# Edge-conditioned graph message passing with residual and layer normalisation

A Trainium2 kernel in raw Bass, and a series of changes to it. Each change is traced through the code, then its result is given.

The kernel first multiplies the node features by the upper half of `Wn1` into a DRAM table, splits `edge_weight` into three bf16 parts, and finds the span of destination nodes of each 512-edge group. `main_loop` then runs 208 groups in 26 turns of eight as a software pipeline: the Tensor, Scalar and Vector engines build the edge features, while the Pool queue gathers table rows into the eight places of `gathered`. Each group's hidden rows are added into `sums` by a one-hot matmul over a 64-node window, and `more_windows` handles wider spans. A final pass applies `Wn2` and `bn2`, adds twice `x`, and normalises each row. Hand-placed semaphores alone order the engines and the DMAs.

## The reference

~~~python
import numpy as np
import jax
import jax.numpy as jnp
def _softmax(x, axis=-1):
    return jax.nn.softmax(x, axis=axis)
def _gelu(x):
    return jax.nn.gelu(x, approximate=True)
def _silu(x):
    return jax.nn.silu(x)
def _sigmoid(x):
    return jax.nn.sigmoid(x)
def _layernorm(x, axis=-1, eps=1e-05):
    m = jnp.mean(x, axis=axis, keepdims=True)
    v = jnp.var(x, axis=axis, keepdims=True)
    return (x - m) / jnp.sqrt(v + eps)
def _scatter_add(tgt, idx, src, axis=0):
    return tgt.at[idx].add(src)
def _segment_sum(src, seg, n):
    return jax.ops.segment_sum(src, seg, n)
kernel_name = 'mk_gnn_resnorm_d1_gnn_r8_602edb'
def setup_inputs(seed: int=0):
    np.random.seed(seed)
    _w = jnp.asarray
    def _rec_inputs():
        import jax
        import jax.numpy as jnp
        _gk = jax.random.key(seed)
        x = -0.0003713 + 1 * jax.random.normal(jax.random.fold_in(_gk, 1), (6250, 128), jnp.float32)
        _s = jax.random.randint(jax.random.fold_in(_gk, 2), (50000,), 0, 6250, jnp.int32)
        _d = jax.random.randint(jax.random.fold_in(_gk, 3), (50000,), 0, 6250, jnp.int32)
        _loop = jnp.arange(6250, dtype=jnp.int32)
        src = jnp.concatenate([_s, _d, _loop])
        dst = jnp.concatenate([_d, _s, _loop])
        _o = jnp.argsort(dst, stable=True)
        src = src[_o]
        dst = dst[_o]
        edge_attr_64 = 0.000102155 + 1.00015 * jax.random.normal(jax.random.fold_in(_gk, 11), (106250, 64), jnp.float32)
        edge_weight = jax.random.uniform(jax.random.fold_in(_gk, 13), (106250,), jnp.float32, 0.0, 0.999999)
        return (x, src, dst, edge_attr_64, edge_weight)
    x, src, dst, edge_attr_64, edge_weight = _rec_inputs()
    def _L0_gnn_setup():
        import jax, jax.numpy as jnp
        import numpy as np
        N_NODES = 12500
        N_EDGES = 62500
        IN_CH = 128
        EDGE_CH = 64
        def _glorot(key, shape):
            fan_in, fan_out = (shape[0], shape[1])
            lim = (6.0 / (fan_in + fan_out)) ** 0.5
            return jax.random.uniform(key, shape, jnp.float32, -lim, lim)
        key = jax.random.key(seed)
        ks = jax.random.split(key, 14)
        x = jax.random.normal(ks[0], (N_NODES, IN_CH), jnp.float32)
        edge_index = jax.random.randint(ks[1], (2, N_EDGES), 0, N_NODES, jnp.int64)
        edge_attr = jax.random.normal(ks[2], (N_EDGES, EDGE_CH), jnp.float32)
        timestamps = jax.random.uniform(ks[3], (N_EDGES,), jnp.float32)
        We1 = _glorot(ks[4], (EDGE_CH, 2 * EDGE_CH))
        be1 = jnp.zeros((2 * EDGE_CH,), jnp.float32)
        We2 = _glorot(ks[5], (2 * EDGE_CH, IN_CH))
        be2 = jnp.zeros((IN_CH,), jnp.float32)
        Wt = _glorot(ks[6], (1, IN_CH))
        bt = jnp.zeros((IN_CH,), jnp.float32)
        Wn1 = _glorot(ks[7], (2 * IN_CH, IN_CH))
        bn1 = jnp.zeros((IN_CH,), jnp.float32)
        Wn2 = _glorot(ks[8], (IN_CH, IN_CH))
        bn2 = jnp.zeros((IN_CH,), jnp.float32)
        return {'x': x, 'edge_index': edge_index, 'edge_attr': edge_attr, 'timestamps': timestamps, 'We1': We1, 'be1': be1, 'We2': We2, 'be2': be2, 'Wt': Wt, 'bt': bt, 'Wn1': Wn1, 'bn1': bn1, 'Wn2': Wn2, 'bn2': bn2}
    _L0_gnn_all = _L0_gnn_setup()
    _L0_gnn_in = {k: v for k, v in _L0_gnn_all.items() if k in ('We1', 'be1', 'We2', 'be2', 'Wt', 'bt', 'Wn1', 'bn1', 'Wn2', 'bn2')}
    del _L0_gnn_all
    return {'x': x, 'src': src, 'dst': dst, 'edge_attr_64': edge_attr_64, 'edge_weight': edge_weight, 'L0_gnn_We1': _L0_gnn_in['We1'], 'L0_gnn_be1': _L0_gnn_in['be1'], 'L0_gnn_We2': _L0_gnn_in['We2'], 'L0_gnn_be2': _L0_gnn_in['be2'], 'L0_gnn_Wt': _L0_gnn_in['Wt'], 'L0_gnn_bt': _L0_gnn_in['bt'], 'L0_gnn_Wn1': _L0_gnn_in['Wn1'], 'L0_gnn_bn1': _L0_gnn_in['bn1'], 'L0_gnn_Wn2': _L0_gnn_in['Wn2'], 'L0_gnn_bn2': _L0_gnn_in['bn2']}
def reference(x, src, dst, edge_attr_64, edge_weight, L0_gnn_We1, L0_gnn_be1, L0_gnn_We2, L0_gnn_be2, L0_gnn_Wt, L0_gnn_bt, L0_gnn_Wn1, L0_gnn_bn1, L0_gnn_Wn2, L0_gnn_bn2):
    import jax
    import jax.numpy as jnp
    def _L0_gnn_ref(x, edge_index, edge_attr, timestamps, We1, be1, We2, be2, Wt, bt, Wn1, bn1, Wn2, bn2):
        import jax, jax.numpy as jnp
        import numpy as np
        N_NODES = 12500
        N_EDGES = 62500
        IN_CH = 128
        EDGE_CH = 64
        def _glorot(key, shape):
            fan_in, fan_out = (shape[0], shape[1])
            lim = (6.0 / (fan_in + fan_out)) ** 0.5
            return jax.random.uniform(key, shape, jnp.float32, -lim, lim)
        ts = timestamps[:, None]
        ef = jax.nn.relu(edge_attr @ We1 + be1) @ We2 + be2
        tw = jax.nn.sigmoid(ts @ Wt + bt)
        ef = ef * tw
        row, col = (edge_index[0], edge_index[1])
        combined = jnp.concatenate([x[row], ef], axis=1)
        msg = jax.nn.relu(combined @ Wn1 + bn1) @ Wn2 + bn2
        out = jax.ops.segment_sum(msg, col, num_segments=x.shape[0])
        return out + x
    edge_index = jnp.stack([src, dst])
    x = _layernorm(x + _L0_gnn_ref(x, edge_index, edge_attr_64, edge_weight, L0_gnn_We1, L0_gnn_be1, L0_gnn_We2, L0_gnn_be2, L0_gnn_Wt, L0_gnn_bt, L0_gnn_Wn1, L0_gnn_bn1, L0_gnn_Wn2, L0_gnn_bn2), axis=-1)
    return x
_drawn_inputs = setup_inputs
def setup_inputs(seed=0):
    import zlib
    import numpy as np
    out = dict(_drawn_inputs(seed))
    spreads = {'L0_gnn_be1': (0.0, 0.1),
     'L0_gnn_be2': (0.0, 0.1),
     'L0_gnn_bt': (0.0, 0.678),
     'L0_gnn_bn1': (0.0, 0.1),
     'L0_gnn_bn2': (0.0, 0.1)}
    factors = {'edge_weight': 8.0, 'L0_gnn_Wt': 7.903}
    for name, (base, spread) in spreads.items():
        noise = np.random.default_rng([zlib.crc32(name.encode()), seed]).standard_normal(out[name].shape)
        drawn = base * np.exp(spread * noise) if base else spread * noise
        out[name] = jnp.asarray(drawn.astype(out[name].dtype))
    for name, factor in factors.items():
        out[name] = (out[name] * factor).astype(out[name].dtype)
    return out
~~~

## The kernel

This version passes the check below.

~~~python
from contextlib import ExitStack
import concourse.bass as bass
from concourse import mybir
ALU = mybir.AluOpType
ACT = mybir.ActivationFunctionType
AX_X = mybir.AxisListType.X
F32 = mybir.dt.float32
BF16 = mybir.dt.bfloat16
I32 = mybir.dt.int32
DVE_ENGINE = mybir.EngineType.DVE
PE_ENGINE = mybir.EngineType.PE
P = 128
TILES = 4
GE = TILES * P
N_WEIGHTS = 11
SG = 4
SE = SG * GE
W = 64
EPS = 1e-5
NT = 125
BT = 4
XCH = 10
PARTS = 3
ORDER = [0, 2, 1, 3]
def gnn_kernel(nc, x, src, dst, edge_attr, edge_weight, We1, be1, We2, be2, Wt, bt, Wn1, bn1, Wn2, bn2, out):
    N, C = x.shape
    E, F = edge_attr.shape
    SUPERS = 1 + E // SE
    G = SUPERS * SG
    SHARED = SUPERS * SE - E
    BODY = 2 * SG
    TURNS = SUPERS // 2
    ROWS = [P, G - P]
    NTILES = N // NT
    BLOCKS = [(t, min(BT, NTILES - t)) for t in range(0, NTILES, BT)]
    CHUNKS = NTILES // XCH
    assert C == P and F == 64 and E % SE and SUPERS % 2 == 0 and P < G <= 2 * P
    assert N % NT == 0 and NTILES % XCH == 0 and 0 < SHARED <= GE
    table = nc.dram_tensor("node_table", (N, C), F32).ap()
    t_parts = nc.dram_tensor("t_parts", (PARTS, G, GE), BF16).ap()
    spans_dram = nc.dram_tensor("spans_dram", (G, 2), I32).ap()
    with ExitStack() as ctx:
        def sb(name, shape, dt=F32):
            return ctx.enter_context(nc.sbuf_tensor(name, shape, dt))
        def psum(name, shape):
            return ctx.enter_context(nc.psum_tensor(name, shape, F32))
        def sem(name):
            return ctx.enter_context(nc.semaphore(name))
        ident = sb("ident", [P, P])
        ones_parts = sb("ones_parts", [PARTS, P], BF16)
        node_ids = sb("node_ids", [P, N + W])
        we1 = sb("we1", [P, C])
        we2 = sb("we2", [P, C])
        wn1 = sb("wn1", [P, 2, C])
        wn2 = sb("wn2", [P, C])
        be1_c, be2_c, wt_c, bt_c = (sb(n, [P, 1]) for n in ("be1_c", "be2_c", "wt_c", "bt_c"))
        bn1_all = sb("bn1_all", [P, C])
        bn2_all = sb("bn2_all", [P, C])
        x_sb = sb("x_sb", [NT, NTILES, C])
        table_sb = sb("table_sb", [NT, 3, BT, C])
        sums = sb("sums", [P, N + W])
        counts = sb("counts", [P, N + W])
        stats = sb("stats", [NT, NTILES, 6])
        mean_var = sb("mean_var", [NT, NTILES, 2])
        std, rstd, shift = (sb(n, [NT, NTILES]) for n in ("std", "rstd", "shift"))
        eps_c = sb("eps_c", [P, 1])
        src_rows = sb("src_rows", [P, 2, GE], I32)
        dst_rows = sb("dst_rows", [P, 2, GE], I32)
        t_split = sb("t_split", [P, 2, PARTS, GE], BF16)
        span_f = sb("span_f", [P, 2, 2])
        span_i = sb("span_i", [P, 2, 2], I32)
        src_e = sb("src_e", [P, G + BODY, TILES])
        dst_e = sb("dst_e", [P, G, TILES])
        spans = sb("spans", [1, G, 2], I32)
        widths = sb("widths", [1, G])
        widest = sb("widest", [1, SUPERS], I32)
        ea = [sb(f"ea{i}", [P, SG, TILES * F]) for i in range(2)]
        tp = [sb(f"tp{i}", [PARTS, SG, GE], BF16) for i in range(2)]
        idx = [sb(f"idx{i}", [P, SG * TILES], I32) for i in range(2)]
        eaT = sb("eaT", [P, 2, 2, P])
        h1 = sb("h1", [P, 2, 2, GE // 2])
        tw = sb("tw", [P, 2, GE])
        efw = sb("efw", [P, 2, GE])
        gathered = sb("gathered", [P, BODY, GE])
        pre = sb("pre", [P, 2, GE])
        h = sb("h", [P, BODY, GE])
        onehot = sb("onehot", [P, 2, TILES, W])
        onehot_more = sb("onehot_more", [P, TILES, W])
        hits = sb("hits", [P, 2, W])
        hits_more = sb("hits_more", [P, W])
        ids_f = h[:, 0:4, :].rearrange("p (a b) e -> p a b e", a=2)
        t_left = h[:, 4:6, :]
        t_rows = h[:, 6:8, :]
        xT = efw[:, :, :].rearrange("p b (t n) -> p b t n", t=BT)
        psT = psum("psT", [P, 2, P])
        psH = psum("psH", [P, 2, 512])
        psB = psum("psB", [P, GE])
        psE = psum("psE", [P, GE])
        psM = psum("psM", [P, GE])
        psA = psum("psA", [P, 512])
        psX = psum("psX", [P, 512])
        banks = [psE, psM]
        weights_in, src_in, dst_in, t_in = (sem(n) for n in ("weights_in", "src_in", "dst_in", "t_in"))
        x_in = [sem(f"x_in{i}") for i in range(CHUNKS)]
        table_out = [sem(f"table_out{i}") for i in range(3)]
        t_out, span_out, spans_in = sem("t_out"), sem("span_out"), sem("spans_in")
        edges_in = [sem(f"edges_in{i}") for i in range(2)]
        gather_in = [sem(f"gather_in{i}") for i in range(BODY)]
        y_out = sem("y_out")
        ident_ready, ones_ready, node_ids_ready, tables_zero = (
            sem(n) for n in ("ident_ready", "ones_ready", "node_ids_ready", "tables_zero"))
        xT_ps, xT_ready, table_ps, table_ready = (sem(n) for n in ("xT_ps", "xT_ready", "table_ps", "table_ready"))
        src_cast, dst_cast, dst_masked = sem("src_cast"), sem("dst_cast"), sem("dst_masked")
        ids_ps, src_e_ready, dst_e_ready = sem("ids_ps"), sem("src_e_ready"), sem("dst_e_ready")
        split_step, span_found, span_ready, spans_ready = (
            sem(n) for n in ("split_step", "span_found", "span_ready", "spans_ready"))
        idx_ready = sem("idx_ready")
        eaT_ps, eaT_ready, h1_ps, h1_ready = (sem(n) for n in ("eaT_ps", "eaT_ready", "h1_ps", "h1_ready"))
        t_ps, tw_ready, ef_ps, efw_ready = (sem(n) for n in ("t_ps", "tw_ready", "ef_ps", "efw_ready"))
        msg_ps, pre_ready, h_ready = (sem(n) for n in ("msg_ps", "pre_ready", "h_ready"))
        onehot_ready, hits_ready, counts_added = (sem(n) for n in ("onehot_ready", "hits_ready", "counts_added"))
        sum_ps, sums_added = sem("sum_ps"), sem("sums_added")
        more_onehot, more_hits, more_counted, more_sum, more_added = (
            sem(n) for n in ("more_onehot", "more_hits", "more_counted", "more_sum", "more_added"))
        y_ps, y_ready, stats_ready, moments_ready = (sem(n) for n in ("y_ps", "y_ready", "stats_ready", "moments_ready"))
        std_ready, rstd_ready, shift_ready, y_done = (sem(n) for n in ("std_ready", "rstd_ready", "shift_ready", "y_done"))
        block = ctx.enter_context(nc.Block())
        x_tiles = x.rearrange("(t n) c -> n t c", n=NT)
        out_tiles = out.rearrange("(t n) c -> n t c", n=NT)
        table_tiles = table.rearrange("(t n) c -> n t c", n=NT)
        def wait(eng, semaphore, value):
            if not (isinstance(value, int) and value <= 0):
                eng.wait_ge(semaphore, value)
        def live(i, k, lag):
            return not isinstance(i, int) or (k >= lag if i == 0 else k < lag)
        def main_loop(eng, step, depth):
            for k in range(BODY):
                step(0, k)
            with eng.Fori(1, TURNS) as i:
                for k in range(BODY):
                    step(i, k)
            for k in range(depth):
                step(TURNS, k)
        def span_of(engine, g):
            return (nc.values_load(spans[0:1, bass.ds(g, 1), 0], engines=(engine,), min_val=0, max_val=N - 1),
                    nc.values_load(spans[0:1, bass.ds(g, 1), 1], engines=(engine,), min_val=0, max_val=N - 1))
        def least_of(engine, g):
            return nc.values_load(spans[0:1, bass.ds(g, 1), 0], engines=(engine,), min_val=0, max_val=N - 1)
        def by_group(a):
            return [a[E - SE:E].rearrange("(g e) -> g e", e=GE),
                    a[0:(P - SG) * GE].rearrange("(g e) -> g e", e=GE),
                    a[(P - SG) * GE:(G - SG) * GE].rearrange("(g e) -> g e", e=GE)]
        @block.sync
        def _(sp):
            def load_rows(tile, a, landed):
                last, first, second = by_group(a)
                sp.dma_start(tile[0:SG, 0, :], last).then_inc(landed, 16)
                sp.dma_start(tile[SG:P, 0, :], first).then_inc(landed, 16)
                sp.dma_start(tile[0:ROWS[1], 1, :], second).then_inc(landed, 16)
            load_rows(src_rows, src, src_in)
            for c in range(CHUNKS):
                sp.dma_start(x_sb[:, c * XCH:(c + 1) * XCH, :],
                             x_tiles[:, c * XCH:(c + 1) * XCH, :]).then_inc(x_in[c], 16)
                if c == 0:
                    load_rows(dst_rows, dst, dst_in)
                if c == 1:
                    load_rows(t_rows, edge_weight, t_in)
            sp.wait_ge(span_ready, 2)
            for b in range(2):
                sp.dma_start(spans_dram[b * P:b * P + ROWS[b], :], span_i[0:ROWS[b], b, :]).then_inc(span_out, 16)
            sp.wait_ge(span_out, 32)
            sp.dma_start(spans[:, :, :], spans_dram.rearrange("(a g) k -> a g k", a=1)).then_inc(spans_in, 16)
            sp.wait_ge(split_step, 12)
            for b in range(2):
                sp.dma_start(t_parts[:, b * P:b * P + ROWS[b], :].rearrange("k g e -> g k e"),
                             t_split[0:ROWS[b], b, :, :]).then_inc(t_out, 16)
            def load_super(m, slot, start):
                if not isinstance(m, int):
                    sp.wait_ge(eaT_ps, (m - 1) * SG)
                    sp.wait_ge(t_ps, (m - 1) * SG)
                sp.dma_start(ea[slot][:, :, :],
                             edge_attr[bass.ds(start, SE), :].rearrange("(g p j) f -> p g (j f)", p=P, j=TILES))\
                    .then_inc(edges_in[slot], 16)
                if isinstance(m, int) and m == 0:
                    sp.wait_ge(t_out, 32)
                sp.dma_start(tp[slot][:, :, :], t_parts[:, bass.ds(m * SG, SG), :]).then_inc(edges_in[slot], 16)
            load_super(0, 0, E - SE)
            load_super(1, 1, 0)
            with sp.Fori(1, TURNS) as i:
                load_super(i * 2, 0, i * (2 * SE) - SE)
                load_super(i * 2 + 1, 1, i * (2 * SE))
            for c in range(CHUNKS):
                sp.wait_ge(y_done, (c + 1) * XCH)
                sp.dma_start(out_tiles[:, c * XCH:(c + 1) * XCH, :],
                             x_sb[:, c * XCH:(c + 1) * XCH, :]).then_inc(y_out, 16)
            sp.wait_ge(y_out, 16 * CHUNKS)
        @block.gpsimd
        def _(pool):
            pool.memset(ident[:, :], 0.0).then_inc(ident_ready, 1)
            pool.wait_ge(ident_ready, 1)
            pool.affine_select(out=ident[:, :], in_=ident[:, :], compare_op=ALU.not_equal, fill=1.0,
                               base=0, pattern=[[-1, P]], channel_multiplier=1).then_inc(ident_ready, 1)
            pool.memset(ones_parts[:, :], 1.0).then_inc(ones_ready, 1)
            pool.memset(eps_c[:, :], EPS).then_inc(ones_ready, 1)
            pool.iota(node_ids[:, :], pattern=[[1, N + W]], base=0, channel_multiplier=0,
                      allow_small_or_imprecise_dtypes=True).then_inc(node_ids_ready, 1)
            pool.memset(sums[:, :], 0.0).then_inc(tables_zero, 1)
            pool.memset(counts[:, :], 0.0).then_inc(tables_zero, 1)
            for r in range(3):
                pool.wait_ge(table_out[r], 16 * len(BLOCKS[r::3]))
            def gather_super(m, slot):
                pool.wait_ge(idx_ready, m + 1)
                pool.nop(nofuse=True)
                for q in range(SG):
                    place = slot * SG + q
                    if not isinstance(m, int):
                        pool.wait_ge(pre_ready, (m - 2) * SG + (q + 1))
                        pool.nop(nofuse=True)
                    for t in range(TILES):
                        n = q * TILES + t
                        pool.indirect_dma_start(
                            gathered[:, place, t * C:(t + 1) * C], None, table,
                            bass.IndirectOffsetOnAxis(idx[slot][:, n:n + 1], 0)).then_inc(gather_in[place], 16)
            gather_super(0, 0)
            gather_super(1, 1)
            with pool.Fori(1, TURNS) as i:
                gather_super(i * 2, 0)
                gather_super(i * 2 + 1, 1)
        @block.scalar
        def _(act):
            col, row = "(c a) -> c a", "(a c) -> a c"
            loads = [(wn1[:, :, :], Wn1.rearrange("(a k) c -> k a c", k=P)),
                     (bn1_all[:, :], bn1.rearrange(row, a=1).to_broadcast([P, C])),
                     (we1[0:F, :], We1), (we1[F:2 * F, :], We1), (we2[:, :], We2),
                     (be1_c[:, :], be1.rearrange(col, a=1)), (be2_c[:, :], be2.rearrange(col, a=1)),
                     (bt_c[:, :], bt.rearrange(col, a=1)), (wt_c[:, :], Wt.rearrange("a c -> c a")),
                     (wn2[:, :], Wn2), (bn2_all[:, :], bn2.rearrange(row, a=1).to_broadcast([P, C]))]
            assert len(loads) == N_WEIGHTS
            for to, of in loads:
                act.dma_start(to, of).then_inc(weights_in, 16)
            def store_table(b):
                t0, n = BLOCKS[b]
                act.wait_ge(table_ready, b + 1)
                act.dma_start(table_tiles[:, t0:t0 + n, :], table_sb[:, b % 3, 0:n, :])\
                    .then_inc(table_out[b % 3], 16)
            for b, (t0, n) in enumerate(BLOCKS):
                act.wait_ge(xT_ps, b + 1)
                if b >= 2:
                    act.wait_ge(table_ps, b - 1)
                nc.scalar.activation(xT[:, b % 2, 0:n, 0:NT],
                                     psH[:, b % 2, :].rearrange("p (t n) -> p t n", t=BT)[:, 0:n, 0:NT],
                                     ACT.Copy).then_inc(xT_ready, 1)
                if b >= 1:
                    store_table(b - 1)
            store_table(len(BLOCKS) - 1)
            act.wait_ge(weights_in, 16 * N_WEIGHTS)
            def step(i, k):
                if live(i, k, 0) and not (isinstance(i, int) and i == TURNS):
                    g = i * BODY + k
                    act.wait_ge(eaT_ps, g + 1)
                    wait(act, h1_ps, g - 1)
                    nc.scalar.activation(eaT[:, k % 2, :, :], psT[:, :, :], ACT.Copy).then_inc(eaT_ready, 1)
                if live(i, k, 1):
                    g = i * BODY + (k - 1)
                    act.wait_ge(h1_ps, g + 1)
                    wait(act, ef_ps, g - 1)
                    nc.scalar.activation(h1[:, (k - 1) % 2, :, :], psH[:, :, 0:GE // 2], ACT.Relu,
                                         bias=be1_c[:, :]).then_inc(h1_ready, 1)
                    act.wait_ge(t_ps, g + 1)
                    wait(act, efw_ready, g - 1)
                    nc.scalar.activation(tw[:, (k - 1) % 2, :], psB[:, :], ACT.Sigmoid, bias=bt_c[:, :],
                                         scale=wt_c[:, :]).then_inc(tw_ready, 1)
                if live(i, k, 3):
                    g = i * BODY + (k - 3)
                    act.wait_ge(pre_ready, g + 1)
                    if (k - 3) % SG == 0:
                        wait(act, sum_ps, g - SG)
                    nc.scalar.activation(h[:, (k - 3) % BODY, :], pre[:, (k - 3) % 2, :], ACT.Relu).then_inc(h_ready, 1)
            act.wait_ge(split_step, 12)
            act.wait_ge(ids_ps, 4)
            main_loop(act, step, 3)
            def normalize(b):
                t0, n = BLOCKS[b]
                act.wait_ge(shift_ready, b + 1)
                for t in range(t0, t0 + n):
                    nc.scalar.activation(x_sb[:, t, :], x_sb[:, t, :], ACT.Identity, bias=shift[:, t:t + 1],
                                         scale=rstd[:, t:t + 1]).then_inc(y_done, 1)
            act.wait_ge(ones_ready, 2)
            for b, (t0, n) in enumerate(BLOCKS):
                act.wait_ge(moments_ready, (t0 + n))
                nc.scalar.activation(std[:, t0:t0 + n], mean_var[:, t0:t0 + n, 1], ACT.Sqrt,
                                     bias=eps_c[0:NT, :]).then_inc(std_ready, 1)
                if b >= 1:
                    normalize(b - 1)
            normalize(len(BLOCKS) - 1)
        @block.tensor
        def _(pe):
            def transpose_ids(a, b, bank):
                rows = ids_f[0:ROWS[b], a, b, :].rearrange("g (p j) -> g j p", j=TILES)
                for q, j in enumerate(ORDER):
                    mm = nc.tensor.transpose(bank[:, q * P:q * P + ROWS[b]], rows[:, j, :],
                                             ident[0:ROWS[b], 0:ROWS[b]])
                mm.then_inc(ids_ps, 1)
            pe.wait_ge(ident_ready, 2)
            pe.wait_ge(src_cast, 2)
            transpose_ids(0, 0, psX)
            transpose_ids(0, 1, psA)
            def transpose_x(b):
                t0, n = BLOCKS[b]
                for c in range(t0 // XCH, (t0 + n - 1) // XCH + 1):
                    pe.wait_ge(x_in[c], 16)
                if b >= 2:
                    pe.wait_ge(xT_ready, b - 1)
                for q in range(n):
                    mm = nc.tensor.transpose(psH[:, b % 2, q * P:q * P + NT], x_sb[:, t0 + q, :], ident[0:NT, 0:NT])
                mm.then_inc(xT_ps, 1)
            def multiply_x(b):
                t0, n = BLOCKS[b]
                pe.wait_ge(xT_ready, b + 1)
                if b >= 2:
                    pe.wait_ge(table_ready, b - 1)
                for q in range(n):
                    mm = nc.tensor.matmul(banks[b % 2][0:NT, q * P:(q + 1) * P], xT[:, b % 2, q, 0:NT], wn1[:, 0, :],
                                          start=True, stop=True)
                mm.then_inc(table_ps, 1)
            transpose_x(0)
            pe.wait_ge(weights_in, 16 * N_WEIGHTS)
            for b in range(len(BLOCKS)):
                if b + 1 < len(BLOCKS):
                    transpose_x(b + 1)
                multiply_x(b)
            pe.wait_ge(dst_masked, 1)
            for b, bank in enumerate((psX, psA)):
                pe.wait_ge(src_e_ready, b + 1)
                transpose_ids(1, b, bank)
            windows = pe.alloc_register("pe_windows")
            pe.reg_mov(windows, 0)
            def more_windows(m, g, place):
                wide = nc.values_load(widest[0:1, bass.ds(m, 1)], engines=(PE_ENGINE,), min_val=0, max_val=N - 1)
                with pe.If(wide >= W):
                    wait(pe, sums_added, g)
                    for q in range(SG):
                        lo, hi = span_of(PE_ENGINE, m * SG + q)
                        with pe.If(hi - lo >= W):
                            with pe.Fori(lo + W, hi + 1, W):
                                pe.reg_add(windows, windows, 1)
                                n = pe.snap(windows, min_val=1)
                                pe.wait_ge(more_onehot, n)
                                for t in range(TILES):
                                    mm = nc.tensor.matmul(psA[:, 0:W], h[:, place + q, t * C:(t + 1) * C],
                                                          onehot_more[:, t, :], start=(t == 0), stop=(t == TILES - 1))
                                mm.then_inc(more_sum, 1)
                                pe.wait_ge(more_added, n)
            def step(i, k):
                if live(i, k, 0) and not (isinstance(i, int) and i == TURNS):
                    g = i * BODY + k
                    if k % SG == 0:
                        pe.wait_ge(edges_in[k // SG], i * 32 + 32)
                    wait(pe, eaT_ready, g)
                    for a in range(2):
                        mm = nc.tensor.transpose(psT[:, a, :], ea[k // SG][:, k % SG, a * P:(a + 1) * P], ident[:, :])
                    mm.then_inc(eaT_ps, 1)
                if live(i, k, 1):
                    g = i * BODY + (k - 1)
                    pe.wait_ge(eaT_ready, g + 1)
                    wait(pe, h1_ready, g)
                    for a in range(2):
                        mm = nc.tensor.matmul(psH[:, a, 0:GE // 2], we1[a * F:(a + 1) * F, :],
                                              eaT[a * F:(a + 1) * F, (k - 1) % 2, :, :], start=True, stop=True)
                    mm.then_inc(h1_ps, 1)
                    wait(pe, tw_ready, g)
                    nc.tensor.matmul(psB[:, :], ones_parts[:, :], tp[(k - 1) // SG % 2][:, (k - 1) % SG, :],
                                     start=True, stop=True).then_inc(t_ps, 1)
                if live(i, k, 2):
                    g = i * BODY + (k - 2)
                    pe.wait_ge(h1_ready, g + 1)
                    wait(pe, efw_ready, g)
                    nc.tensor.matmul(psE[:, :], we2[:, :], h1[:, (k - 2) % 2, :, :], start=True, stop=True)\
                        .then_inc(ef_ps, 1)
                if live(i, k, 3):
                    g = i * BODY + (k - 3)
                    pe.wait_ge(efw_ready, g + 1)
                    wait(pe, pre_ready, g)
                    for t in range(TILES):
                        mm = nc.tensor.matmul(psM[:, t * P:(t + 1) * P], efw[:, (k - 3) % 2, t * P:(t + 1) * P],
                                              wn1[:, 1, :], start=True, stop=True)
                    mm.then_inc(msg_ps, 1)
                if live(i, k, 4):
                    g = i * BODY + (k - 4)
                    pe.wait_ge(h_ready, g + 1)
                    if k % SG == SG - 1:
                        more_windows(i * 2 + (k - 4) // SG, g, (k - 4) // SG % 2 * SG)
                    pe.wait_ge(onehot_ready, g + 1)
                    wait(pe, sums_added, g)
                    for t in range(TILES):
                        mm = nc.tensor.matmul(psA[:, 0:W], h[:, (k - 4) % BODY, t * C:(t + 1) * C],
                                              onehot[:, (k - 4) % 2, t, :], start=(t == 0), stop=(t == TILES - 1))
                    mm.then_inc(sum_ps, 1)
            pe.wait_ge(dst_e_ready, 2)
            pe.wait_ge(table_ready, len(BLOCKS))
            pe.wait_ge(spans_ready, 2)
            pe.wait_ge(ones_ready, 1)
            main_loop(pe, step, 4)
            pe.wait_ge(sums_added, G)
            pe.wait_ge(counts_added, G)
            for b, (t0, n) in enumerate(BLOCKS):
                if b >= 2:
                    pe.wait_ge(y_ready, b - 1)
                for q in range(n):
                    at = slice((t0 + q) * NT, (t0 + q + 1) * NT)
                    rows = banks[b % 2][0:NT, q * P:(q + 1) * P]
                    nc.tensor.matmul(rows, sums[:, at], wn2[:, :], start=True, stop=False)
                    mm = nc.tensor.matmul(rows, counts[:, at], bn2_all[:, :], start=False, stop=True)
                mm.then_inc(y_ps, 1)
        @block.vector
        def _(dve):
            for a, rows, landed, cast in ((0, src_rows, src_in, src_cast), (1, dst_rows, dst_in, dst_cast)):
                dve.wait_ge(landed, 48)
                for b in range(2):
                    nc.vector.tensor_copy(ids_f[0:ROWS[b], a, b, :], rows[0:ROWS[b], b, :]).then_inc(cast, 1)
            nc.vector.memset(src_e[:, G:G + BODY, :], 0.0)
            def spread(ids, b, bank, ready):
                nc.vector.tensor_copy(ids[:, b * P:b * P + ROWS[b], :].rearrange("p g q -> p q g"),
                                      bank[:, :].rearrange("p (q g) -> p q g", q=TILES)[:, :, 0:ROWS[b]])\
                    .then_inc(ready, 1)
            def stage_indices(m, slot):
                nc.vector.tensor_copy(idx[slot][:, :], src_e[:, bass.ds(m * SG, SG), :].rearrange("p g q -> p (g q)"))\
                    .then_inc(idx_ready, 1)
            for b, bank in enumerate((psX, psA)):
                dve.wait_ge(ids_ps, b + 1)
                spread(src_e, b, bank, src_e_ready)
            dve.wait_ge(src_e_ready, 2)
            stage_indices(0, 0)
            stage_indices(1, 1)
            dve.wait_ge(dst_cast, 2)
            for b in range(2):
                for n, op in enumerate((ALU.min, ALU.max)):
                    nc.vector.tensor_reduce(span_f[0:ROWS[b], b, n:n + 1], ids_f[0:ROWS[b], 1, b, :], AX_X, op)\
                        .then_inc(span_found, 1)
            dve.wait_ge(span_found, 4)
            for b in range(2):
                nc.vector.tensor_copy(span_i[0:ROWS[b], b, :], span_f[0:ROWS[b], b, :]).then_inc(span_ready, 1)
            nc.vector.memset(ids_f[0:1, 1, 0, 0:SHARED], -1.0).then_inc(dst_masked, 1)
            dve.wait_ge(t_in, 48)
            def split_t(s):
                b, part = s % 2, s // 2
                R = ROWS[b]
                left = t_left[0:R, b, :]
                if s >= 2:
                    dve.wait_ge(split_step, s - 1)
                if part == 0:
                    ins = nc.vector.tensor_copy(
                        left.rearrange("g (o i p) -> g o i p", o=2, i=2),
                        t_rows[0:R, b, :].rearrange("g (p i o) -> g o i p", i=2, o=2))
                elif part % 2:
                    ins = nc.vector.tensor_copy(t_split[0:R, b, part // 2, :], left)
                else:
                    ins = nc.vector.tensor_tensor(left, left, t_split[0:R, b, part // 2 - 1, :], ALU.subtract)
                ins.then_inc(split_step, 1)
            dve.wait_ge(weights_in, 16 * N_WEIGHTS)
            for b, (t0, n) in enumerate(BLOCKS):
                if b < 12:
                    split_t(b)
                dve.wait_ge(table_ps, b + 1)
                if b >= 3:
                    dve.wait_ge(table_out[b % 3], b // 3 * 16)
                nc.vector.tensor_tensor(table_sb[:, b % 3, 0:n, :],
                                        banks[b % 2][0:NT, 0:n * C].rearrange("p (t c) -> p t c", c=C),
                                        bn1_all[0:NT, :].rearrange("p (a c) -> p a c", a=1).to_broadcast([NT, n, C]),
                                        ALU.add).then_inc(table_ready, 1)
            for b, bank in enumerate((psX, psA)):
                dve.wait_ge(ids_ps, b + 3)
                spread(dst_e, b, bank, dst_e_ready)
            dve.wait_ge(spans_in, 16)
            nc.vector.tensor_tensor(widths[:, :], spans[:, :, 1], spans[:, :, 0], ALU.subtract).then_inc(spans_ready, 1)
            dve.wait_ge(spans_ready, 1)
            nc.vector.tensor_reduce(widest[:, :], widths[:, :].rearrange("a (m g) -> a m g", g=SG), AX_X, ALU.max)\
                .then_inc(spans_ready, 1)
            dve.wait_ge(dst_e_ready, 2)
            dve.wait_ge(node_ids_ready, 1)
            dve.wait_ge(tables_zero, 2)
            dve.wait_ge(spans_ready, 2)
            windows = dve.alloc_register("dve_windows")
            dve.reg_mov(windows, 0)
            def find_hits(to, lo, g):
                return nc.vector.tensor_tensor(
                    to, node_ids[:, bass.ds(lo, W)].rearrange("p (a w) -> p a w", a=1).to_broadcast([P, TILES, W]),
                    dst_e[:, bass.ds(g, 1), :].rearrange("p a t -> p (a t)").rearrange("p (t a) -> p t a", a=1)
                    .to_broadcast([P, TILES, W]), ALU.is_equal)
            def add_tiles(to, hot):
                return nc.vector.tensor_reduce(to, hot.rearrange("p t w -> p w t"), AX_X, ALU.add)
            def add_at(to, lo, what):
                at = to[:, bass.ds(lo, W)]
                return nc.vector.tensor_tensor(at, at, what, ALU.add)
            def more_windows(m, g, counted):
                wide = nc.values_load(widest[0:1, bass.ds(m, 1)], engines=(DVE_ENGINE,), min_val=0, max_val=N - 1)
                with dve.If(wide >= W):
                    wait(dve, sums_added, g)
                    wait(dve, counts_added, counted)
                    for q in range(SG):
                        lo, hi = span_of(DVE_ENGINE, m * SG + q)
                        with dve.If(hi - lo >= W):
                            with dve.Fori(lo + W, hi + 1, W) as at:
                                dve.reg_add(windows, windows, 1)
                                n = dve.snap(windows, min_val=1)
                                find_hits(onehot_more[:, :, :], at, m * SG + q).then_inc(more_onehot, 1)
                                dve.wait_ge(more_onehot, n)
                                add_tiles(hits_more[:, :], onehot_more[:, :, :]).then_inc(more_hits, 1)
                                dve.wait_ge(more_hits, n)
                                add_at(counts, at, hits_more[:, :]).then_inc(more_counted, 1)
                                dve.wait_ge(more_sum, n)
                                add_at(sums, at, psA[:, 0:W]).then_inc(more_added, 1)
                                dve.wait_ge(more_counted, n)
                                dve.wait_ge(more_added, n)
            least = {}
            def step(i, k):
                if live(i, k, 3):
                    g = i * BODY + (k - 3)
                    least[(k - 3) % BODY] = lo = least_of(DVE_ENGINE, g)
                    wait(dve, sum_ps, g - 1)
                    find_hits(onehot[:, (k - 3) % 2, :, :], lo, g).then_inc(onehot_ready, 1)
                if live(i, k, 2):
                    g = i * BODY + (k - 2)
                    dve.wait_ge(ef_ps, g + 1)
                    dve.wait_ge(tw_ready, g + 1)
                    wait(dve, msg_ps, g - 1)
                    nc.vector.scalar_tensor_tensor(efw[:, (k - 2) % 2, :], psE[:, :], be2_c[:, :], tw[:, (k - 2) % 2, :],
                                                   ALU.add, ALU.mult).then_inc(efw_ready, 1)
                if live(i, k, 3):
                    g = i * BODY + (k - 3)
                    dve.wait_ge(onehot_ready, g + 1)
                    add_tiles(hits[:, (k - 3) % 2, :], onehot[:, (k - 3) % 2, :, :]).then_inc(hits_ready, 1)
                    dve.wait_ge(msg_ps, g + 1)
                    place = (k - 3) % BODY
                    dve.wait_ge(gather_in[place], (i if k < 3 else i + 1) * (16 * TILES))
                    wait(dve, h_ready, g - 1)
                    nc.vector.tensor_tensor(pre[:, (k - 3) % 2, :], psM[:, :], gathered[:, place, :], ALU.add)\
                        .then_inc(pre_ready, 1)
                    if place % SG == SG - 1 and not (isinstance(i, int) and i == TURNS):
                        stage_indices(i * 2 + (k - 3) // SG + 2, place // SG)
                    dve.wait_ge(hits_ready, g + 1)
                    wait(dve, counts_added, g)
                    add_at(counts, lo, hits[:, (k - 3) % 2, :]).then_inc(counts_added, 1)
                if live(i, k, 4):
                    g = i * BODY + (k - 4)
                    if k % SG == SG - 1:
                        last = isinstance(i, int) and i == TURNS
                        more_windows(i * 2 + (k - 4) // SG, g, G if last else g + 2)
                    lo = least_of(DVE_ENGINE, g) if k == 0 or (k - 4) % BODY not in least else least[(k - 4) % BODY]
                    dve.wait_ge(sum_ps, g + 1)
                    wait(dve, sums_added, g)
                    add_at(sums, lo, psA[:, 0:W]).then_inc(sums_added, 1)
            main_loop(dve, step, 4)
            def rescale(b):
                t0, n = BLOCKS[b]
                at = slice(t0, t0 + n)
                dve.wait_ge(std_ready, b + 1)
                nc.vector.reciprocal(rstd[:, at], std[:, at]).then_inc(rstd_ready, 1)
                dve.wait_ge(rstd_ready, b + 1)
                nc.vector.scalar_tensor_tensor(shift[:, at], mean_var[:, at, 0], -1.0, rstd[:, at], ALU.mult, ALU.mult)\
                    .then_inc(shift_ready, 1)
            for b, (t0, n) in enumerate(BLOCKS):
                rows = x_sb[:, t0:t0 + n, :]
                dve.wait_ge(y_ps, b + 1)
                nc.vector.scalar_tensor_tensor(rows, rows, 2.0,
                                               banks[b % 2][0:NT, 0:n * C].rearrange("p (t c) -> p t c", c=C),
                                               ALU.mult, ALU.add).then_inc(y_ready, 1)
                dve.wait_ge(y_ready, b + 1)
                for t in range(t0, t0 + n):
                    nc.vector.bn_stats(stats[:, t, :], x_sb[:, t, :]).then_inc(stats_ready, 1)
                for t in range(t0, t0 + n):
                    dve.wait_ge(stats_ready, t + 1)
                    nc.vector.bn_aggr(mean_var[:, t, :], stats[:, t, :]).then_inc(moments_ready, 1)
                if b >= 1:
                    rescale(b - 1)
            rescale(len(BLOCKS) - 1)
_INS = ['x', 'src', 'dst', 'edge_attr_64', 'edge_weight', 'L0_gnn_We1', 'L0_gnn_be1', 'L0_gnn_We2', 'L0_gnn_be2',
        'L0_gnn_Wt', 'L0_gnn_bt', 'L0_gnn_Wn1', 'L0_gnn_bn1', 'L0_gnn_Wn2', 'L0_gnn_bn2']
_OUT = ((6250, 128), 'float32')
def kernel(**inputs):
    import numpy as _np
    import concourse.bacc as _bacc
    from concourse import mybir as _mybir
    from concourse.bass_utils import run_bass_kernel_spmd as _run
    nc = _bacc.Bacc("TRN2", target_bir_lowering=False, num_devices=1)
    arrays, args = {}, []
    for name in _INS:
        a = _np.ascontiguousarray(inputs[name])
        arrays[f"in_{name}"] = a
        args.append(nc.dram_tensor(f"in_{name}", a.shape, _mybir.dt.from_np(a.dtype), kind="ExternalInput").ap())
    shape, dtype = _OUT
    args.append(nc.dram_tensor("out_y", shape, _mybir.dt.from_np(_np.dtype(dtype)), kind="ExternalOutput").ap())
    gnn_kernel(nc, *args)
    r = _run(nc, [arrays], core_ids=[0])
    return r.results[0]["out_y"]
~~~

## The check

Each version is built for the chip and then run in the instruction-level simulator with its race detector on. The run must end, and the outputs must be finite and agree with the reference within bounds. A version can fail by a data race (a PSUM bank conflict among them), a semaphore race, a deadlock, NaN or inf, wrong values, a read of memory that it has not written, or a refusal by the build. The simulator fills memory that was never written with NaN and refuses most reads of bytes that still belong to an earlier tile.

## Change 1, to the kernel above

This one passes the check and is taken as given; a later change starts from it.

~~~diff
--- before.py
+++ after.py
@@ -210,12 +210,12 @@
                 pool.wait_ge(table_out[r], 16 * len(BLOCKS[r::3]))
             def gather_super(m, slot):
                 pool.wait_ge(idx_ready, m + 1)
-                pool.nop(nofuse=True)
+                pool.nop()
                 for q in range(SG):
                     place = slot * SG + q
                     if not isinstance(m, int):
                         pool.wait_ge(pre_ready, (m - 2) * SG + (q + 1))
-                        pool.nop(nofuse=True)
+                        pool.nop()
                     for t in range(TILES):
                         n = q * TILES + t
                         pool.indirect_dma_start(
@@ -472,7 +472,7 @@
                 dve.wait_ge(ids_ps, b + 3)
                 spread(dst_e, b, bank, dst_e_ready)
             dve.wait_ge(spans_in, 16)
-            nc.vector.tensor_tensor(widths[:, :], spans[:, :, 1], spans[:, :, 0], ALU.subtract).then_inc(spans_ready, 1)
+            nc.vector.tensor_tensor(widths[:, :], spans[:, :, 1], spans[:, :, 0], ALU.subtract).then_inc(spans_ready, 0 + 1)
             dve.wait_ge(spans_ready, 1)
             nc.vector.tensor_reduce(widest[:, :], widths[:, :].rearrange("a (m g) -> a m g", g=SG), AX_X, ALU.max)\
                 .then_inc(spans_ready, 1)
@@ -514,6 +514,8 @@
                                 dve.wait_ge(more_added, n)
             least = {}
             def step(i, k):
+                if k == 0 or k == 4:
+                    pass
                 if live(i, k, 3):
                     g = i * BODY + (k - 3)
                     least[(k - 3) % BODY] = lo = least_of(DVE_ENGINE, g)
~~~

## Change 2, on top of change 1

~~~diff
--- before.py
+++ after.py
@@ -210,12 +210,10 @@
                 pool.wait_ge(table_out[r], 16 * len(BLOCKS[r::3]))
             def gather_super(m, slot):
                 pool.wait_ge(idx_ready, m + 1)
-                pool.nop()
                 for q in range(SG):
                     place = slot * SG + q
                     if not isinstance(m, int):
                         pool.wait_ge(pre_ready, (m - 2) * SG + (q + 1))
-                        pool.nop()
                     for t in range(TILES):
                         n = q * TILES + t
                         pool.indirect_dma_start(
~~~

The change removes both `pool.nop` calls from `gather_super`, so each wait is followed directly by the next wait or by `indirect_dma_start`. Two things are to be checked: whether the `idx_ready` wait alone keeps the gathers from reading `idx[slot]` before `stage_indices` writes it, and whether the `pre_ready` wait alone keeps them from overwriting a `gathered` slot still to be read.

`pool.wait_ge(idx_ready, m + 1)` stands in the Pool stream ahead of all 16 gathers of super `m`. Increment `m + 1` is attached to the `tensor_copy` that fills `idx[slot]`, and an increment attached to an engine instruction fires when that instruction completes. The wait is served on the issuing sequencer before the DMA is dispatched, so the Pool cores start on the offsets only after they are written. The removed nop read nothing, wrote nothing and signalled nothing.

Place `slot * SG + q` of `gathered` was last used by group `(m - 2) * SG + q`, because two supers of four groups fill the eight places. The Vector add that reads the place carries `.then_inc(pre_ready, 1)`, one per group, so `pre_ready` reaches `(m - 2) * SG + (q + 1)` when that add has finished. `pool.wait_ge(pre_ready, (m - 2) * SG + (q + 1))` precedes the four gathers into the place. Supers 0 and 1 skip this wait and write places that no group has read yet.

Verdict: it passes the check.

Result: the version passed the check.

## Change 3, on top of change 2

~~~diff
--- before.py
+++ after.py
@@ -210,10 +210,12 @@
                 pool.wait_ge(table_out[r], 16 * len(BLOCKS[r::3]))
             def gather_super(m, slot):
                 pool.wait_ge(idx_ready, m + 1)
+                pool.nop(nofuse=True)
                 for q in range(SG):
                     place = slot * SG + q
                     if not isinstance(m, int):
                         pool.wait_ge(pre_ready, (m - 2) * SG + (q + 1))
+                        pool.nop(nofuse=True)
                     for t in range(TILES):
                         n = q * TILES + t
                         pool.indirect_dma_start(
@@ -396,8 +398,7 @@
                     mm.then_inc(sum_ps, 1)
             pe.wait_ge(dst_e_ready, 2)
             pe.wait_ge(table_ready, len(BLOCKS))
-            pe.wait_ge(spans_ready, 2)
-            pe.wait_ge(ones_ready, 1)
+            pe.wait_ge(spans_ready, 1)
             main_loop(pe, step, 4)
             pe.wait_ge(sums_added, G)
             pe.wait_ge(counts_added, G)
~~~

The change puts both `nofuse=True` nops back into `gather_super`, lowers the Tensor engine's `spans_ready` wait from 2 to 1, and deletes its `ones_ready` wait. Two things are to be checked: whether the memset of `ones_parts` is ordered before the first matmul into `psB`, and whether the `tensor_reduce` into `widest` is ordered before the Tensor engine loads `widest` in `more_windows`.

The Pool engine writes `ones_parts` with `pool.memset(ones_parts[:, :], 1.0).then_inc(ones_ready, 1)`, after the `affine_select` that brings `ident_ready` to 2. The Tensor engine reads it in `step(0, 1)`, in the matmul into `psB`. Before that it waits on `ident_ready`, `src_cast`, `x_in`, `xT_ready`, `weights_in`, `dst_masked`, `src_e_ready`, `dst_e_ready`, `table_ready`, `spans_ready`, `edges_in` and `eaT_ready`. `wait(pe, tw_ready, g)` has `g` = 0 and emits nothing. All of these are raised by Vector or Scalar work or by DMAs, apart from `ident_ready`, and the only Pool signal behind any of them is `ident_ready` at 2. The Vector waits on `node_ids_ready` and `tables_zero` come after `spans_ready` is raised. Nothing orders the memset before the matmul's read: a data race.

For `widest` the order survives. The Tensor engine waits for `efw_ready` of 1 in `step(0, 3)`. The Vector engine makes that increment only after its own `dve.wait_ge(spans_ready, 2)`. `more_windows` first loads `widest` in `step(0, 7)`. The unordered read of `ones_parts` comes earlier and stands.

Verdict: it fails with a data race.

Result: the version failed with a data race.

~~~text
RaceCondition: Single-core race (core 0)
READ(ones_parts) without proper synchronization with prior op WRITE(ones_parts) which is Pool instruction #8, but this READ is only synchronized with Pool instructions through #7.
Prior Instruction I-144 :  PL Memset out=[dt.bfloat16@ones_parts_set:[[128, 3], [1, 128]]] mode=Const constant=16256  update:S[ones_ready]++1
Current Instruction I-964 :  PE Matmult out=[dt.float32@psB_set:[[512, 128], [1, 512]]] in=[dt.bfloat16@tp0_set:[[2048, 3], [1, 512]], dt.bfloat16@ones_parts_set:[[128, 3], [1, 128]]] start_tensor_calc=True stop_tensor_calc=True tile_size=(32, 128) tile_position=(0, 0)  update:S[t_ps]++1
~~~

## Change 4, on top of change 2

~~~diff
--- before.py
+++ after.py
@@ -66,6 +66,7 @@
         eps_c = sb("eps_c", [P, 1])
         src_rows = sb("src_rows", [P, 2, GE], I32)
         dst_rows = sb("dst_rows", [P, 2, GE], I32)
+        t_rows = sb("t_rows", [P, 2, GE])
         t_split = sb("t_split", [P, 2, PARTS, GE], BF16)
         span_f = sb("span_f", [P, 2, 2])
         span_i = sb("span_i", [P, 2, 2], I32)
@@ -90,7 +91,6 @@
         hits_more = sb("hits_more", [P, W])
         ids_f = h[:, 0:4, :].rearrange("p (a b) e -> p a b e", a=2)
         t_left = h[:, 4:6, :]
-        t_rows = h[:, 6:8, :]
         xT = efw[:, :, :].rearrange("p b (t n) -> p b t n", t=BT)
         psT = psum("psT", [P, 2, P])
         psH = psum("psH", [P, 2, 512])
~~~

The change gives `t_rows` its own SBUF tensor of shape `[P, 2, GE]` in place of the view `h[:, 6:8, :]`. Two things are to be checked: whether all SBUF tensors together fit the usable bytes per partition with this one added, and whether `load_rows` and `split_t` address the same rows of the new `t_rows`, with `t_in` ordering the load before the read.

The new `t_rows` is `[P, 2, GE]` in fp32: 2 × 512 × 4 = 4,096 bytes per partition. As a view of `h` it took none. The Trainium skill's page "SBUF — State Buffer" leaves about 208 KiB per partition, 212,992 bytes. With 32-byte padding, `node_ids`, `sums` and `counts` take 75,840, `x_sb` 25,600, and `gathered` and `h` 32,768. `ea`, `tp`, `src_rows`, `dst_rows`, `t_split`, `table_sb`, `h1`, `tw`, `efw` and `pre` take 53,248. The remaining tensors up to and including `onehot` take 20,608.

That is 208,064, and `t_rows` makes it 212,160. At most 832 bytes are left, while the next line, `onehot_more = sb("onehot_more", [P, TILES, W])`, asks for 4 × 64 × 4 = 1,024. The allocation cannot be met.

The second place is consistent in itself: `load_rows` and `split_t` use the same rows of one tensor, and three DMAs of 16 raise `t_in` to the 48 that the Vector engine waits for. None of that is emitted, because allocation stops before the first instruction.

Verdict: the build refuses it.

Result: the version was refused by the build.

~~~text
AssertionError: ran out of SBUF while allocating tensor onehot_more (dt.float32[128, 4, 64]); need 1024B, have 672B (base=228672, top=229344)
  line 593, in kernel: gnn_kernel(nc, *args)
  line 89, in gnn_kernel: onehot_more = sb("onehot_more", [P, TILES, W])
  line 44, in sb: return ctx.enter_context(nc.sbuf_tensor(name, shape, dt))
~~~
